# A change to a kernel

A Trainium2 kernel in raw Bass. Each change is traced through the code before it is run; then its result is given, and at the end why.

## The inputs

The reference program's inputs, by name, type and shape:

~~~text
L0_attn_a_x: float32 [16, 256, 128]
L0_attn_a_w_qkv: float32 [384, 128]
L0_attn_a_b_qkv: float32 [384]
L0_attn_a_w_out: float32 [128, 128]
L0_attn_a_b_out: float32 [128]
L0_attn_a_omega: float32 [2, 16, 8, 32]
L0_attn_a_quad_nodes: float32 [2]
L0_attn_a_quad_weights: float32 [2]
L0_attn_b_ln_g: float32 [128]
L0_attn_b_ln_b: float32 [128]
L0_attn_b_in_proj_w: float32 [512, 128]
L0_attn_b_conv_w: float32 [256, 1, 4]
L0_attn_b_conv_b: float32 [256]
L0_attn_b_x_proj_w: float32 [40, 256]
L0_attn_b_dt_proj_w: float32 [256, 8]
L0_attn_b_dt_proj_b: float32 [256]
L0_attn_b_A_log: float32 [256, 16]
L0_attn_b_D: float32 [256]
L0_attn_b_out_proj_w: float32 [128, 256]
L0_attn_b_glu_w: float32 [256, 128]
L0_attn_b_glu_b: float32 [256]
L0_ffn_w_gate: float32 [352, 128]
L0_ffn_w_up: float32 [352, 128]
L0_ffn_w_down: float32 [128, 352]
~~~

## The kernel

This version passes the check below. Parts that the changes do not touch are left out, as marked.

~~~python
from contextlib import ExitStack
import concourse.bass as bass
from concourse import mybir
ALU = mybir.AluOpType
ACT = mybir.ActivationFunctionType
AXIS = mybir.AxisListType
F32 = mybir.dt.float32
BF16 = mybir.dt.bfloat16
U32 = mybir.dt.uint32
P = 128
C = 128
BATCH, SEQ = 16, 256
SEQS = 2
TILES = SEQS * SEQ // P
TOK = SEQS * SEQ
GROUPS = BATCH // SEQS
HEADS, HD = 16, 8
NODES, FEAT = 2, 32
PAIRS = HEADS // 2
PH = NODES * FEAT
HALF = HEADS // 2
CE = HD + 1
CR = HALF * CE
CHUNKS = SEQ // P
HID = 352
# ... lines 26 to 28 left out
DT = INNER // P
SLOTS = SEQS * PAIRS
# ... lines 31 to 37 left out
QKV_BANKS = [2, 3, 1, 0]
assert SLOTS == STATES
class Group:
    def __init__(self, register, offset):
        self.register, self.offset = register, offset
# ... lines 43 to 45 left out
class Turn:
    def __init__(self, register, i):
        offset = 0 if register is not None else i
        self.new, self.mid, self.old = [Group(register, offset - k) for k in range(3)]
        self.has_new = i < GROUPS
        self.has_mid = 1 <= i <= GROUPS
        self.has_old = i >= 2
class Events:
    def __init__(self, sem, per_group, unit):
        self.sem, self.per_group, self.unit = sem, per_group, unit
    def at(self, group, n):
        return group.times(self.per_group * self.unit, (2 * self.per_group + n) * self.unit)
def build(nc, x_in, w_qkv_t, b_qkv, w_out_t, b_out, omega_t, nodes, weights, ln_g, ln_b, in_wx_t,
# ... lines 59 to 61 left out
    def sb(name, shape, dtype=F32):
        return ctx.enter_context(nc.sbuf_tensor(name, shape, dtype))
# ... lines 64 to 66 left out
    def events(name, per_group, unit=1):
        e = Events(sem(name), per_group, unit)
        every_event.append(e)
        return e
    with ctx:
        bank = ctx.enter_context(nc.psum_tensor("bank", [P, 8, 512], F32))
        ident = sb("ident", [P, P])
        causal = sb("causal", [P, P])
        stack_id = sb("stack_id", [PARTS * BC, BC])
        spread = sb("spread", [PARTS * BC, BC, P], BF16)
# ... lines 77 to 83 stand in the diff
        node = sb("node", [P, 1])
        root2s = sb("root2s", [P, 1])
        minus_s = sb("minus_s", [P, 1])
# ... lines 87 to 96 left out
        neg_a = sb("neg_a", [P, DT, STATES])
        dskip = sb("dskip", [P, DT])
        wmix = sb("wmix", [P, DT, C])
# ... lines 100 to 106 stand in the diff
        xa = sb("xa", [P, TILES, C])
        xab = sb("xab", [P, TILES, C])
        att = sb("att", [P, TILES, C])
# ... lines 110 to 112 left out
        qk = sb("qk", [P, TILES, 2 * C])
# ... lines 114 to 116 left out
        vext = sb("vext", [P, TILES, 2, HALF * (CR + CE)])
        znt = sb("znt", [P, SEQS, 2, SEQ])
# ... lines 119 to 123 left out
        ctx_t = sb("ctx_t", [CR, 2 * SEQ])
        rden = sb("rden", [P, CHUNKS * HEADS])
        x1 = sb("x1", [P, TILES, C])
        x2 = sb("x2", [P, TILES, C])
# ... lines 128 to 150 left out
        x3 = sb("x3", [P, TILES, C])
        x4 = sb("x4", [P, TILES, C])
        wnat = state[:].rearrange("p s k t -> p (s k t)")[:, 0:6 * P + HID]
        wround = read[:].rearrange("p s k t -> p (s k t)")[:, 0:6 * P + HID]
# ... lines 155 to 164 left out
        class Norm:
            def __init__(self, name):
                self.stats = sb(name + "_stats", [P, TILES, 6])
                self.mean_var = sb(name + "_mv", [P, TILES, 2])
                self.rstd = sb(name + "_rstd", [P, TILES])
                self.counted = events(name + "_counted", 1)
                self.var = events(name + "_var", 1)
                self.eps = events(name + "_eps", 1)
# ... lines 173 to 179 stand in the diff
                self.rounded = rounded[:, 0:n]
                self.magic = magic[:, 0:n]
        class Ffn:
            def __init__(self, name, first_bank):
                self.bank = first_bank
                self.norm = Norm(name + "_ln")
# ... lines 186 to 196 stand in the diff
                self.xt = events(name + "_xt", 1)
                self.gates_ps = events(name + "_gates_in_psum", 2)
# ... lines 199 to 204 stand in the diff
                self.ht_done = events(name + "_ht", 2)
                self.down_ps = events(name + "_down_in_psum", 2)
                self.result = events(name + "_result", 2)
# ... lines 208 to 210 left out
        ffn_a = Ffn("a_ffn", 0)
        ffn_b = Ffn("b_ffn", 4)
# ... lines 213 to 217 left out
        qkv_ps = events("a_qkv_in_psum", TILES)
        qk_done = events("a_qk_biased", TILES)
        v_done = events("a_v_biased", TILES)
# ... lines 221 to 265 left out
        parts_done = events("b_bc_parts", 1)
        dt_ps = events("b_dt_in_psum", DT)
        dt_abs_done = events("b_dt_abs", DT)
        dt_pos_done = events("b_dt_positive", DT)
# ... lines 270 to 272 left out
        dtu_done = events("b_dtu", 1)
# ... lines 274 to 308 left out
        def _(sp):
            def load(dst, src):
                sp.dma_start(dst, src).then_inc(loaded, 16)
                loaded_n[0] += 16
            for e in every_event:
                sp.sem_inc(e.sem, 2 * e.per_group * e.unit)
            load(wnat[:, 0:2 * P].rearrange("p (k c) -> p k c", k=2),
                 w_gate[0:2 * P].rearrange("(k p) c -> p k c", p=P))
            load(wnat[0:HID - 2 * P, 2 * P:3 * P], w_gate[2 * P:HID])
            load(wnat[:, 3 * P:5 * P].rearrange("p (k c) -> p k c", k=2),
                 w_up[0:2 * P].rearrange("(k p) c -> p k c", p=P))
# ... lines 320 to 326 stand in the diff
            for h in range(HEADS):
                load(omega[HD * h:HD * (h + 1), (h // 2) % 2, PH * (h % 2):PH * (h % 2 + 1)],
                     omega_t[HD * h:HD * (h + 1)])
            for k in range(P // FEAT):
                r = k % NODES
                load(node[FEAT * k:FEAT * (k + 1)], nodes[r:r + 1].partition_broadcast(FEAT))
                load(scale_f[FEAT * k:FEAT * (k + 1)], weights[r:r + 1].partition_broadcast(FEAT))
            load(lng[:], ln_g)
            load(lnb[:], ln_b)
            load(wxp[:], in_wx_t)
            load(convw[:], conv_w.rearrange("(k p) t -> p k t", p=P))
            load(convb[:], conv_b)
            load(wz[:], in_wz_t)
            for k in range(PARTS):
                load(wx[:, :, BC * k:BC * (k + 1)],
                     x_w_t[:, RANK:].rearrange("(k p) m -> p k m", p=P))
            load(wx[:, :, PARTS * BC:], x_w_t[:, 0:RANK].rearrange("(k p) m -> p k m", p=P))
            load(wdt[PARTS * BC:PARTS * BC + RANK], dt_w_t)
            load(bdt[:], dt_b)
            load(neg_a[:], a_log.rearrange("(k p) n -> p k n", p=P))
            load(dskip[:], d_skip)
            load(wmix[:], mix_out_t.rearrange("(k p) c -> p k c", p=P))
            load(wglu[:], glu_w_t)
            load(bglu[:], glu_b)
# ... lines 351 to 356 left out
            def store_out(group):
                sp.wait_ge(ffn_b.result.sem, ffn_b.result.at(group, 2))
                carry_wait(sp)
                sp.dma_start(tiles_of(out_tiles, group), x4[:]).then_inc(stored.sem, 16)
# ... lines 361 to 367 left out
            sp.wait_ge(stored.sem, stored.at(Group(None, GROUPS), 0))
        @block.gpsimd
# ... lines 370 to 376 stand in the diff
            pool.memset(decay[:, :, :, :, 0:1], 0.0).then_inc(built, 1)
            n += 2
            pool.wait_ge(built, n)
            pool.memset(vext[:].rearrange("p t g (h e) -> p (t g) h e", e=CR + CE)[
                :, :, :, HD:CE], 1.0).then_inc(built, 1)
# ... lines 382 to 398 left out
            pool.tensor_scalar(minus_s[:], node[:], -1.0, 0.0, ALU.mult, ALU.add).then_inc(built, 1)
# ... lines 400 to 403 left out
            pool.tensor_tensor(root2s[:], root2s[:], plus_half[:], ALU.pow).then_inc(built, 1)
            pool.tensor_tensor(scale_f[:], scale_f[:], plus_half[:], ALU.pow).then_inc(built, 1)
            n += 2
            pool.wait_ge(built, n)
            pool.tensor_scalar(scale_f[:], scale_f[:], 1.0 / FEAT, 0.0, ALU.mult, ALU.add
                               ).then_inc(built, 1)
            n += 1
            assert n == BUILT
            pool.wait_ge(built, n)
            def deviation(norm, group):
                pool.wait_ge(norm.var.sem, norm.var.at(group, 1))
                carry_wait(pool)
                pool.tensor_scalar(norm.rstd[:], norm.mean_var[:, :, 1], LN_EPS, 1.0,
                                               ALU.add, ALU.mult).then_inc(norm.eps.sem, 1)
                pool.wait_ge(norm.eps.sem, norm.eps.at(group, 1))
                pool.tensor_tensor(norm.rstd[:], norm.rstd[:], minus_half[:, 0:TILES],
# ... lines 420 to 425 stand in the diff
                    blocks(f.hq[:].rearrange("p t n -> p (t n)")),
                    blocks(q.rounded), across(q.scale[:], q.blocks), ALU.mult).then_inc(
# ... lines 428 to 436 left out
            def attention_rest(turn, k):
                new, mid = turn.new, turn.mid
                if turn.has_new and k == 0:
                    deviation(norm_a, new)
                if turn.has_mid and k == 2:
                    deviation(ffn_a.norm, mid)
                if turn.has_new and k == 3:
# ... lines 444 to 466 left out
            def mixer_rest(turn, k):
# ... lines 468 to 478 left out
                if turn.has_mid and k == 5:
                    pool.wait_ge(norm_o.normed.sem, norm_o.normed.at(mid, TILES))
                    pool.wait_ge(x3_done.sem, x3_done.at(old, 1))
                    pool.tensor_tensor(xskip[:], x2[:], skip[:], ALU.add).then_inc(
                        xskip_done.sem, 1)
                if turn.has_mid and k in (4, 5):
# ... lines 485 to 487 left out
                    for delay in range(1, TAPS):
# ... lines 489 to 492 left out
                        pool.tensor_tensor(total[:, :, delay:], total[:, :, delay:],
                                           tap[:, :, 0:SEQ - delay], ALU.add).then_inc(
# ... lines 495 to 507 left out
                if turn.has_mid and k == 9:
                    pool.wait_ge(mid2_done.sem, mid2_done.at(mid, 1))
                    pool.tensor_tensor(bc_rest[2 * BC:], bc_rest[2 * BC:], bc_parts[2 * BC:],
                                       ALU.subtract).then_inc(rest2_done.sem, 1)
                    pool.wait_ge(rest2_done.sem, rest2_done.at(mid, 1))
                    carry_wait(pool)
                    pool.tensor_copy(bc_parts[2 * BC:], bc_rest[2 * BC:]).then_inc(
                        parts_done.sem, 1)
                    pool.wait_ge(parts_done.sem, parts_done.at(mid, 1))
                if turn.has_mid and k == 13:
                    pool.wait_ge(dt_log_done.sem, dt_log_done.at(mid, 1))
                    pool.wait_ge(dt_pos_done.sem, dt_pos_done.at(mid, DT))
                    pool.tensor_tensor(dt[:], dt_abs[:], dt_pos[:], ALU.add).then_inc(
# ... lines 521 to 523 left out
                    pool.tensor_tensor(dtu[:], dt[:], u[:], ALU.mult).then_inc(dtu_done.sem, 1)
# ... lines 525 to 535 left out
        def _(act):
# ... lines 537 to 539 left out
            act.activation(wgate[:], bank[:, 0, 0:HID], ACT.Copy).then_inc(copied, 1)
            act.activation(wup[:], bank[:, 1, 0:HID], ACT.Copy).then_inc(copied, 1)
            act.activation(wdown[:, 0:2], bank[:, 2, 0:2 * P].rearrange("p (k c) -> p k c", c=P),
                           ACT.Copy, scale=0.5).then_inc(copied, 1)
# ... lines 544 to 552 left out
            def decay_in(gb, s):
                if s == 0:
                    act.wait_ge(dt_done.sem, dt_done.at(gb, 1))
                act.wait_ge(state_done.sem, state_done.at(gb, s - 1))
                for k in range(DT):
                    last = act.activation(
                        decay[:, s % 2, k, :, 1:],
                        dt[:, k].rearrange("p (b t) -> p b t", b=SEQS)[:, :, 1:], ACT.Exp,
                        scale=neg_a[:, k, s:s + 1])
                last.then_inc(decay_done.sem, 1)
            def c_out(gb, s):
                act.wait_ge(bc_ps.sem, bc_ps.at(gb, s + 1))
                act.wait_ge(read_done.sem, read_done.at(gb, s - 1))
                act.activation(c_row[:, s % 2], bank[:, 5], ACT.Copy).then_inc(c_row_done.sem, 1)
            def cross(ga, s):
                act.wait_ge(s_diag_done.sem, s_diag_done.at(ga, s + 1))
                act.wait_ge(ctx_ps.sem, ctx_ps.at(ga, max(s + 1 - S_BUFFERS, 0)))
                act.activation(s_sb[:, s % S_BUFFERS, :, P:SEQ], bank[:, 1:3, P:SEQ], ACT.Copy).then_inc(
                    s_cross_done.sem, 1)
            def context_t(group, b):
                act.wait_ge(ctx_ps.sem, ctx_ps.at(group, PAIRS * (b + 1)))
                act.wait_ge(ctx_tok_ps.sem, ctx_tok_ps.at(group, b))
                act.activation(ctx_t[:], bank[0:CR, 3], ACT.Copy).then_inc(ctx_t_done.sem, 1)
            def ffn_tanh(f, group, pair):
                act.wait_ge(f.gates_ps.sem, f.gates_ps.at(group, pair + 1))
                act.wait_ge(f.gu_used.sem, f.gu_used.at(group, pair))
                act.activation(f.tanh[:], bank[:, f.bank:f.bank + 2, 0:HID], ACT.Tanh, scale=0.5
                               ).then_inc(f.tanh_done.sem, 1)
            def ffn_ht(f, group, pair):
                act.wait_ge(f.ht_ps.sem, f.ht_ps.at(group, pair + 1))
                act.activation(
                    f.ht[:, :, 0:2], bank[:, f.bank:f.bank + 2, 0:2 * P].rearrange(
                        "p b (k t) -> p b k t", t=P), ACT.Copy)
                act.activation(f.ht[0:96, :, 2], bank[0:96, f.bank:f.bank + 2, 2 * P:3 * P],
                               ACT.Copy).then_inc(f.ht_done.sem, 1)
            def attention_rest(turn, k):
                new, mid = turn.new, turn.mid
                if turn.has_mid and k == 0:
                    act.wait_ge(att_t_ps.sem, att_t_ps.at(mid, 1))
                    act.activation(att_t[:], bank[:, 0], ACT.Copy).then_inc(att_t_done.sem, 1)
# ... lines 593 to 598 stand in the diff
                                   qk[:].rearrange("p t c -> p (t c)"), ACT.Square).then_inc(squared.sem, 1)
                if turn.has_mid and k == 5:
                    act.wait_ge(ffn_a.xt_ps.sem, ffn_a.xt_ps.at(mid, 1))
                    act.activation(ffn_a.xqt[:], bank[:, 0], ACT.Copy).then_inc(ffn_a.xt.sem, 1)
                if turn.has_mid and k in (6, 11):
                    ffn_tanh(ffn_a, mid, (k - 6) // 5)
                if turn.has_new and k == 7:
# ... lines 606 to 610 left out
                if turn.has_new and k == 12:
                    for b in range(SEQS):
                        act.wait_ge(znt_ps.sem, znt_ps.at(new, b + 1))
                        act.activation(
                            znt[:, b], bank[:, 3].rearrange("p (k t) -> p k t", k=2), ACT.Copy
                        ).then_inc(znt_done.sem, 1)
                if turn.has_mid and k in (9, 13):
                    ffn_ht(ffn_a, mid, (k - 9) // 4)
            def mixer_rest(turn, k):
# ... lines 620 to 651 left out
                if turn.has_mid and k == 7:
                    act.wait_ge(xdbl_ps.sem, xdbl_ps.at(mid, 1))
                    act.activation(xdbl[:], bank[0:PARTS * BC + RANK, 7], ACT.Copy).then_inc(
                        xdbl_done.sem, 1)
                if turn.has_mid and k in (10, 11):
# ... lines 657 to 660 left out
                    act.activation(dt_pos[:, c], bank[:, 7], ACT.Relu, bias=bdt[:, c:c + 1]
                                   ).then_inc(dt_pos_done.sem, 1)
# ... lines 663 to 669 left out
                if turn.has_old and k == 7:
                    act.wait_ge(ffn_b.xt_ps.sem, ffn_b.xt_ps.at(old, 1))
                    act.activation(ffn_b.xqt[:], bank[:, 6], ACT.Copy).then_inc(ffn_b.xt.sem, 1)
                if turn.has_old and k in (8, 12):
                    ffn_tanh(ffn_b, old, (k - 8) // 4)
# ... lines 675 to 683 stand in the diff
                    if turn.has_old and k + 1 < SLOTS:
                        decay_in(turn.old, k + 1)
                        c_out(turn.old, k + 1)
                    attention_rest(turn, k)
                if turn.has_new:
                    features_in(turn.new, 0)
                for k in range(SLOTS):
                    if turn.has_new and k + 1 < SLOTS:
                        features_in(turn.new, k + 1)
                    if turn.has_new:
                        if k == PAIRS + 1:
# ... lines 695 to 700 stand in the diff
            n = 0
            def step(instruction):
# ... lines 703 to 712 left out
            nb = (6 * P + HID) // FP4_BLOCK
            scale, inv = wscale[:, :, 0], wscale[:, :, 1]
            step(dve.tensor_reduce(scale, blocks(wq), AXIS.X, ALU.max, apply_absolute_value=True))
            step(dve.tensor_scalar(scale, scale, 1.0 / 6.0, 1e-12, ALU.mult, ALU.max))
            step(dve.reciprocal(inv, scale))
            step(dve.tensor_tensor(blocks(wq), blocks(wq), across(inv, nb), ALU.mult))
            step(dve.tensor_scalar(wround.bitcast(U32), wq.bitcast(U32), EXPONENT, None,
# ... lines 720 to 730 left out
            dve.wait_ge(built, BUILT)
# ... lines 732 to 740 left out
            def normalise(norm, group, src, dst):
                dve.wait_ge(norm.dev.sem, norm.dev.at(group, 1))
                for t in range(TILES):
                    dve.tensor_scalar(
                        dst[:, t], src[:, t], norm.mean_var[:, t, 0:1], norm.rstd[:, t:t + 1],
                        ALU.subtract, ALU.mult).then_inc(norm.normed.sem, 1)
            def round_start(f, group, q, values, guard, n):
                step = f.steps
                dve.tensor_reduce(q.scale[:], blocks(values), AXIS.X, ALU.max,
                                  apply_absolute_value=True).then_inc(step.sem, 1)
                dve.wait_ge(step.sem, step.at(group, n + 1))
                dve.tensor_scalar(q.scale[:], q.scale[:], 1.0 / 6.0, guard, ALU.mult, ALU.max
                                  ).then_inc(step.sem, 1)
                dve.wait_ge(step.sem, step.at(group, n + 2))
                dve.reciprocal(q.inv[:], q.scale[:]).then_inc(step.sem, 1)
                dve.wait_ge(step.sem, step.at(group, n + 3))
                dve.tensor_tensor(blocks(values), blocks(values), across(q.inv[:], q.blocks),
                                  ALU.mult).then_inc(step.sem, 1)
            def round_end(f, group, q, values, n):
                step = f.steps
                dve.wait_ge(step.sem, step.at(group, n + 4))
                dve.tensor_scalar(q.magic.bitcast(U32), values.bitcast(U32), EXPONENT, None,
                                  ALU.bitwise_and).then_inc(step.sem, 1)
                dve.wait_ge(step.sem, step.at(group, n + 5))
# ... lines 765 to 773 stand in the diff
                dve.wait_ge(f.norm.normed.sem, f.norm.normed.at(group, TILES))
# ... lines 775 to 781 stand in the diff
                                      f.xq_done.sem, 1)
            def hidden_start(f, group, pair):
                dve.wait_ge(f.tanh_done.sem, f.tanh_done.at(group, pair + 1))
# ... lines 785 to 801 stand in the diff
                dve.tensor_tensor(
                    dst[:, tiles], bank[:, f.bank + 2, 0:2 * C].rearrange("p (t c) -> p t c", c=C),
                    x_src[:, tiles], ALU.add).then_inc(f.result.sem, 1)
# ... lines 805 to 814 left out
            def drive(gb, s):
                dve.wait_ge(bc_ps.sem, bc_ps.at(gb, s + 1))
                dve.wait_ge(read_done.sem, read_done.at(gb, s - 1))
                dve.tensor_tensor(
                    state[:, s % 2], dtu[:], bank[:, 4].unsqueeze(1).broadcast_to([P, DT, TOK]),
                    ALU.mult).then_inc(drive_done.sem, 1)
            def scan(gb, s):
                dve.wait_ge(decay_done.sem, decay_done.at(gb, s + 1))
                dve.wait_ge(drive_done.sem, drive_done.at(gb, s + 1))
                dve.tensor_tensor_scan(
                    state[:, s % 2].rearrange("p k t -> p (k t)"),
                    decay[:, s % 2].rearrange("p k b t -> p (k b t)"),
                    state[:, s % 2].rearrange("p k t -> p (k t)"), 0.0, ALU.mult, ALU.add).then_inc(
                        state_done.sem, 1)
# ... lines 829 to 836 left out
            def attention_out(ga, b):
                dve.wait_ge(ctx_tok_ps.sem, ctx_tok_ps.at(ga, b + 1))
                o = bank[:, 3, 0:CHUNKS * HEADS * (HD + 1)].rearrange("p (h e) -> p h e", e=HD + 1)
                dve.tensor_scalar(rden[:], o[:, :, HD], 1e-6, None, ALU.max
                                  ).then_inc(den_steps.sem, 1)
                dve.wait_ge(den_steps.sem, den_steps.at(ga, 2 * b + 1))
                dve.reciprocal(rden[:], rden[:]).then_inc(den_steps.sem, 1)
                dve.wait_ge(den_steps.sem, den_steps.at(ga, 2 * b + 2))
                dve.tensor_tensor(
# ... lines 846 to 860 stand in the diff
                    dve.wait_ge(x_loaded.sem, x_loaded.at(new, 1))
                    statistics(norm_a, new, xa)
                if turn.has_new and k == 1:
                    dve.wait_ge(att_t_ps.sem, att_t_ps.at(mid, 1))
                    normalise(norm_a, new, xa, xn_a)
                if turn.has_mid and k == 2:
                    dve.wait_ge(proj_out_ps.sem, proj_out_ps.at(mid, 1))
                    dve.wait_ge(residual.sem, residual.at(mid, 1))
                    dve.tensor_tensor(x1[:], bank[:, 1].rearrange("p (t c) -> p t c", c=C),
                                      xab[:], ALU.add).then_inc(x1_done.sem, 1)
                    dve.wait_ge(x1_done.sem, x1_done.at(mid, 1))
                    statistics(ffn_a.norm, mid, x1)
# ... lines 873 to 881 stand in the diff
                    dve.wait_ge(squared.sem, squared.at(new, 1))
                    dve.tensor_reduce(
                        sumsq_qk[:], qk_sq[:].rearrange("p k (h d) -> p (k h) d", d=HD), AXIS.X,
                        ALU.add).then_inc(sumsq.sem, 1)
# ... lines 886 to 888 left out
                if turn.has_mid and k in (7, 11):
                    hidden_start(ffn_a, mid, (k - 7) // 4)
                if turn.has_mid and k in (8, 12):
                    hidden_end(ffn_a, mid, (k - 8) // 4)
                if turn.has_new and k == 10:
                    dve.wait_ge(rnorm_done.sem, rnorm_done.at(new, 1))
                    for b in range(SEQS):
                        rows = slice(CHUNKS * b, CHUNKS * (b + 1))
                        cols = slice(CHUNKS * 2 * HEADS * b, CHUNKS * 2 * HEADS * (b + 1))
                        v = qk[:, rows].rearrange("p t (h d) -> p (t h) d", d=HD)
                        dve.tensor_tensor(
                            v, v, rnorm[:, cols].unsqueeze(2).broadcast_to(
                                [P, CHUNKS * 2 * HEADS, HD]), ALU.mult).then_inc(zn_done.sem, 1)
# ... lines 902 to 904 left out
                if turn.has_mid and k == 15:
                    dve.wait_ge(ffn_a.result.sem, ffn_a.result.at(mid, 2))
                    statistics(norm_o, mid, x2)
            def mixer_rest(turn, k):
# ... lines 909 to 921 left out
                if turn.has_old and k == 3:
# ... lines 923 to 926 left out
                    dve.scalar_tensor_tensor(glu_t[:], bank[:, 6], bglu[:, 0:1], gate_t[:],
                                             ALU.add, ALU.mult).then_inc(glu_done.sem, 1)
                if turn.has_old and k == 4:
                    dve.wait_ge(glu_tok_ps.sem, glu_tok_ps.at(old, 1))
                    dve.wait_ge(xskip_done.sem, xskip_done.at(old, 1))
                    dve.tensor_tensor(x3[:], bank[:, 6].rearrange("p (t c) -> p t c", c=C),
                                      xskip[:], ALU.add).then_inc(x3_done.sem, 1)
                    dve.wait_ge(x3_done.sem, x3_done.at(old, 1))
                    statistics(ffn_b.norm, old, x3)
                if turn.has_mid and k == 6:
                    for c in range(DT):
                        dve.wait_ge(tanh_z_done.sem, tanh_z_done.at(mid, c + 1))
                        dve.scalar_tensor_tensor(silu_z[:, c], tanh_z[:, c], 1.0, bank[:, 4 + c],
                                                 ALU.add, ALU.mult).then_inc(silu_z_done.sem, 1)
                    for c in range(DT):
                        dve.wait_ge(half_x_done.sem, half_x_done.at(mid, c + 1))
                        dve.wait_ge(tanh_x_done.sem, tanh_x_done.at(mid, c + 1))
                        dve.scalar_tensor_tensor(u[:, c], tanh_x[:, c], 1.0, half_x[:, c],
                                                 ALU.add, ALU.mult).then_inc(u_done.sem, 1)
                if turn.has_old and k == 5:
                    ffn_normalise(ffn_b, old, x3)
                    ffn_input_start(ffn_b, old)
                if turn.has_old and k == 6:
                    ffn_input_end(ffn_b, old)
                if turn.has_old and k in (9, 13):
# ... lines 952 to 971 stand in the diff
                for k in range(SLOTS):
                    if turn.has_new:
                        if k + 1 < SLOTS:
                            features(turn.new, k + 1)
                        mask(turn.new, k)
# ... lines 977 to 982 stand in the diff
            pe.wait_ge(built, BUILT)
            pe.wait_ge(derived, DERIVED)
# ... lines 985 to 999 left out
            def project(ga, s):
                b, j = divmod(s, PAIRS)
                pe.wait_ge(znt_done.sem, znt_done.at(ga, b + 1))
                pe.wait_ge(sq_done.sem, sq_done.at(ga, s))
                rows = slice(32 * (j // 2), 32 * (j // 2 + 1))
                pe.matmul(bank[:, 0], omega[rows, j % 2], znt[rows, b], start=True,
                          stop=True).then_inc(proj_ps.sem, 1)
# ... lines 1007 to 1018 left out
            def context(ga, s, heads):
# ... lines 1020 to 1024 left out
                for h in heads:
# ... lines 1026 to 1028 left out
                    pe.matmul(o, vext[:, CHUNKS * b, half, columns], s_sb[:, s % S_BUFFERS, h, 0:SEQ],
                              start=(head == 0), stop=False)
                    last = pe.matmul(o[:, P:], vext[:, CHUNKS * b + 1, half, columns],
# ... lines 1032 to 1035 left out
            def context_by_token(group, b):
                pe.wait_ge(ctx_t_done.sem, ctx_t_done.at(group, b + 1))
                for k in range(CHUNKS):
                    for half in range(2):
                        last = pe.transpose(
                            bank[:, 3, CR * (2 * k + half):CR * (2 * k + half + 1)],
                            ctx_t[:, SEQ * half + P * k:SEQ * half + P * (k + 1)],
                            ident[0:CR, 0:CR])
                last.then_inc(ctx_tok_ps.sem, 1)
            def spread_bc(gb, s):
                pe.wait_ge(drive_done.sem, drive_done.at(gb, s))
                pe.wait_ge(c_row_done.sem, c_row_done.at(gb, s))
                pe.matmul(bank[:, 4], spread[:, s], bc_parts[:], start=True, stop=True)
# ... lines 1049 to 1054 stand in the diff
                                     start=(s == 0), stop=(s == STATES - 1))
                last.then_inc(y_ps.sem, 1)
            def gates(f, group, pair):
                for t in range(2):
                    tile = f.xqt[:, (2 * pair + t) * P:(2 * pair + t + 1) * P]
                    last = pe.matmul(bank[:, f.bank + t, 0:HID], tile, wgate[:], start=True,
                                     stop=True)
                last.then_inc(f.gates_ps.sem, 1)
            def ups(f, group, pair):
                pe.wait_ge(f.result.sem, f.result.at(group, pair))
                for t in range(2):
                    tile = f.xqt[:, (2 * pair + t) * P:(2 * pair + t + 1) * P]
                    last = pe.matmul(bank[:, f.bank + 2 + t, 0:HID], tile, wup[:], start=True,
                                     stop=True)
                last.then_inc(f.gu_ps.sem, 1)
            def hidden_t(f, group, pair):
                pe.wait_ge(f.hq_done.sem, f.hq_done.at(group, pair + 1))
# ... lines 1072 to 1076 left out
            def down(f, group, pair):
                pe.wait_ge(f.ht_done.sem, f.ht_done.at(group, pair + 1))
                for t in range(2):
                    for k, (c0, size) in enumerate(HCH):
                        last = pe.matmul(bank[:, f.bank + 2, t * C:(t + 1) * C],
# ... lines 1082 to 1084 left out
            def attention_rest(turn, k):
                new, mid = turn.new, turn.mid
                if turn.has_mid and k == 0:
                    pe.wait_ge(att_done.sem, att_done.at(mid, SEQS))
                    transpose_tiles(bank[:, 0], att).then_inc(att_t_ps.sem, 1)
                if turn.has_mid and k == 1:
                    pe.wait_ge(att_t_done.sem, att_t_done.at(mid, 1))
                    for t in range(TILES):
                        last = pe.matmul(bank[:, 1, t * C:(t + 1) * C], att_t[:, t * P:(t + 1) * P],
                                         wout[:], start=True, stop=True)
                    last.then_inc(proj_out_ps.sem, 1)
                if turn.has_new and k == 2:
                    pe.wait_ge(norm_a.normed.sem, norm_a.normed.at(new, TILES))
                    transpose_tiles(bank[:, 0], xn_a).then_inc(xnt_ps.sem, 1)
                if turn.has_new and k == 3:
                    pe.wait_ge(xnt.sem, xnt.at(new, 1))
# ... lines 1101 to 1108 stand in the diff
                    pe.wait_ge(ffn_a.xq_done.sem, ffn_a.xq_done.at(mid, 1))
                    transpose_tiles(bank[:, 0], ffn_a.xq[:].rearrange(
                        "p (t c) -> p t c", c=C)).then_inc(ffn_a.xt_ps.sem, 1)
                if turn.has_mid and k == 6:
                    pe.wait_ge(ffn_a.xt.sem, ffn_a.xt.at(mid, 1))
                    gates(ffn_a, mid, 0)
                    ups(ffn_a, mid, 0)
                if turn.has_mid and k in (9, 13):
                    hidden_t(ffn_a, mid, (k - 9) // 4)
                if turn.has_mid and k in (10, 14):
                    down(ffn_a, mid, (k - 10) // 4)
                if turn.has_mid and k == 10:
                    gates(ffn_a, mid, 1)
                if turn.has_mid and k == 11:
                    ups(ffn_a, mid, 1)
                if turn.has_new and k == 12:
                    pe.wait_ge(ffn_a.gu_used.sem, ffn_a.gu_used.at(mid, 2))
                    for b in range(SEQS):
# ... lines 1127 to 1134 left out
            def mixer_rest(turn, k):
# ... lines 1136 to 1146 left out
                if turn.has_old and k == 2:
                    pe.wait_ge(gelu_done.sem, gelu_done.at(old, 1))
                    pe.matmul(bank[:, 6], wglu[:, 0:C], mix_t[:], start=True, stop=True)
                    pe.matmul(bank[:, 7], wglu[:, C:], mix_t[:], start=True, stop=True).then_inc(
# ... lines 1151 to 1172 left out
                if turn.has_mid and k in (10, 11):
                    c = k - 10
                    pe.wait_ge(xdbl_done.sem, xdbl_done.at(mid, 1))
                    pe.wait_ge(ffn_b.gu_used.sem, ffn_b.gu_used.at(old, 1))
                    pe.wait_ge(dt_pos_done.sem, dt_pos_done.at(mid, c))
                    pe.matmul(bank[:, 7], wdt[96:96 + RANK, c * P:(c + 1) * P],
                              xdbl[96:96 + RANK], start=True, stop=True).then_inc(dt_ps.sem, 1)
                if turn.has_old and k == 7:
                    pe.wait_ge(ffn_b.xq_done.sem, ffn_b.xq_done.at(old, 1))
                    transpose_tiles(bank[:, 6], ffn_b.xq[:].rearrange(
                        "p (t c) -> p t c", c=C)).then_inc(ffn_b.xt_ps.sem, 1)
                if turn.has_old and k == 8:
                    pe.wait_ge(ffn_b.xt.sem, ffn_b.xt.at(old, 1))
# ... lines 1186 to 1188 left out
                    gates(ffn_b, old, 0)
                    ups(ffn_b, old, 0)
                if turn.has_old and k in (11, 15):
                    hidden_t(ffn_b, old, (k - 11) // 4)
                if turn.has_old and k == 12:
                    down(ffn_b, old, 0)
                if turn.has_old and k == 12:
                    if turn.has_mid:
                        pe.wait_ge(dt_pos_done.sem, dt_pos_done.at(mid, DT))
                    gates(ffn_b, old, 1)
# ... lines 1199 to 1210 stand in the diff
                    if turn.has_old:
                        if k + 1 < SLOTS:
                            spread_bc(old, k + 1)
# ... lines 1214 to 1224 stand in the diff
                            project(new, k + 1)
                        if k > 1:
                            context(new, k - 2, [0])
                        scores(new, k, [0])
                        if k > 1:
                            context(new, k - 2, [1])
                        scores(new, k, [1])
# ... lines 1232 to 1237 stand in the diff
                if turn.has_old:
                    down(ffn_b, old, 1)
            turns(pe, body)
def blocks(values):
# ... lines 1242 to 1248 stand in the diff
    import concourse.bacc as bacc
    from concourse.bass_utils import run_bass_kernel_spmd
    nc = bacc.Bacc("TRN2", target_bir_lowering=False, num_devices=1)
    a = {k: np.asarray(v) for k, v in inputs.items()}
    A, B, F = "L0_attn_a_", "L0_attn_b_", "L0_ffn_"
    def columns(v):
        return v.reshape(-1, P).T
# ... lines 1256 to 1262 stand in the diff
        "nodes": a[A + "quad_nodes"],
        "weights": a[A + "quad_weights"],
        "ln_g": columns(a[B + "ln_g"]),
# ... lines 1266 to 1291 left out
~~~

## The check

Each version is built for the chip and then run in the instruction-level simulator with its race detector on. The run must end, and the outputs must be finite and agree with the reference within bounds. A version can fail by a data race, a semaphore race, a deadlock, NaN or inf, wrong values, a read of memory that it has not written, or a refusal by the build. The simulator fills memory that was never written with NaN and refuses most reads of bytes that still belong to an earlier tile.

## Change 1, to the kernel above

~~~diff
--- before.py
+++ after.py
@@ -77,7 +77,8 @@
         minus_half = sb("minus_half", [P, P])
         plus_half = sb("plus_half", [P, 1])
         wqkv = sb("wqkv", [P, 3 * C])
-        bqkv = sb("bqkv", [P, 3 * C])
+        bqkv = sb("bqkv", [1, 3 * C])
+        ones = sb("ones", [1, P])
         wout = sb("wout", [P, C])
         bout = sb("bout", [P, C])
         omega = sb("omega", [P, 2, P])
@@ -100,7 +101,6 @@
         wglu = sb("wglu", [P, 2 * C])
         bglu = sb("bglu", [P, 2])
         wscale = sb("wscale", [P, (6 * P + HID) // FP4_BLOCK, 2])
-        magic = sb("magic", [P, 2 * HID])
         wgate = sb("wgate", [P, HID])
         wup = sb("wup", [P, HID])
         wdown = sb("wdown", [P, 3, C])
@@ -173,7 +173,7 @@
                 self.dev = events(name + "_rstd_ready", 1)
                 self.normed = events(name + "_normed", TILES)
         class Quant:
-            def __init__(self, name, n, rounded):
+            def __init__(self, name, n, rounded, magic):
                 self.n, self.blocks = n, n // FP4_BLOCK
                 self.scale = sb(name + "_scale", [P, self.blocks])
                 self.inv = sb(name + "_inv", [P, self.blocks])
@@ -186,11 +186,12 @@
                 self.xq = sb(name + "_xq", [P, TILES * C])
                 self.xqt = sb(name + "_xqt", [P, TOK])
                 rounded = sb(name + "_rounded", [P, 2 * HID])
-                self.quant_x = Quant(name + "_qx", TILES * C, rounded)
+                magic = sb(name + "_magic", [P, 2 * HID])
+                self.quant_x = Quant(name + "_qx", TILES * C, rounded, magic)
                 self.tanh = self.h = self.hq = sb(name + "_h", [P, 2, HID])
                 self.ht = sb(name + "_ht", [P, 2, 3, P])
-                self.quant_h = Quant(name + "_qh", 2 * HID, rounded)
-                self.steps = events(name + "_vector_steps", 7 + 2 * 8)
+                self.quant_h = Quant(name + "_qh", 2 * HID, rounded, magic)
+                self.steps = events(name + "_vector_steps", 7 + 2 * 7)
                 self.x_rounded = events(name + "_x_rounded", 1)
                 self.xq_done = events(name + "_xq", 1)
                 self.xt_ps = events(name + "_xt_in_psum", 1)
@@ -199,6 +200,7 @@
                 self.gu_ps = events(name + "_gate_up_in_psum", 2)
                 self.tanh_done = events(name + "_tanh", 2)
                 self.gu_used = events(name + "_gate_up_used", 2)
+                self.h_lifted = events(name + "_h_plus_magic", 2)
                 self.h_rounded = events(name + "_h_rounded", 2)
                 self.hq_done = events(name + "_hq", 2)
                 self.ht_ps = events(name + "_ht_in_psum", 2)
@@ -320,7 +322,7 @@
             load(wnat[0:HID - 2 * P, 5 * P:6 * P], w_up[2 * P:HID])
             load(wnat[:, 6 * P:], w_down)
             load(wqkv[:], w_qkv_t)
-            load(bqkv[:], b_qkv.partition_broadcast(P))
+            load(bqkv[:], b_qkv)
             load(wout[:], w_out_t)
             load(bout[:], b_out.partition_broadcast(P))
             sp.wait_ge(cleared, 3)
@@ -370,7 +372,7 @@
         def _(pool):
             n = 0
             for tile, value in ((ident, 0.0), (causal, 1.0), (stack_id, 0.0), (minus_half, -0.5),
-                                (plus_half, 0.5)):
+                                (plus_half, 0.5), (ones, 1.0)):
                 pool.memset(tile[:], value).then_inc(built, 1)
                 n += 1
             pool.memset(vext[:], 0.0).then_inc(built, 1)
@@ -420,6 +422,9 @@
                                                ALU.pow).then_inc(norm.dev.sem, 1)
             def scale_hidden(f, group, pair):
                 q = f.quant_h
+                pool.wait_ge(f.h_lifted.sem, f.h_lifted.at(group, pair + 1))
+                pool.tensor_tensor(q.rounded, q.rounded, q.magic, ALU.subtract).then_inc(
+                    f.h_rounded.sem, 1)
                 pool.wait_ge(f.h_rounded.sem, f.h_rounded.at(group, pair + 1))
                 pool.wait_ge(f.ht_ps.sem, f.ht_ps.at(group, pair))
                 pool.tensor_tensor(
@@ -593,6 +598,16 @@
                 if turn.has_new and k == 2:
                     act.wait_ge(xnt_ps.sem, xnt_ps.at(new, 1))
                     act.activation(xnt_a[:], bank[:, 0], ACT.Copy).then_inc(xnt.sem, 1)
+                if turn.has_new and k == 4:
+                    for t in range(TILES):
+                        act.wait_ge(qkv_ps.sem, qkv_ps.at(new, t + 1))
+                        act.activation(qk[:, t], bank[:, QKV_BANKS[t], 0:2 * C], ACT.Copy
+                                       ).then_inc(qk_done.sem, 1)
+                        act.activation(
+                            vext[:, t].rearrange("p g (h e) -> p g h e", e=CR + CE)[:, :, :, 0:HD],
+                            bank[:, QKV_BANKS[t], 2 * C:3 * C].rearrange(
+                                "p (g h d) -> p g h d", g=2, d=HD), ACT.Copy).then_inc(
+                                    v_done.sem, 1)
                 if turn.has_new and k == 5:
                     act.wait_ge(qk_done.sem, qk_done.at(new, TILES))
                     act.activation(qk_sq[:].rearrange("p k t -> p (k t)"),
@@ -675,9 +690,6 @@
                 if turn.has_old and k in (11, 15):
                     ffn_ht(ffn_b, old, (k - 11) // 4)
             def body(turn):
-                if turn.has_old:
-                    decay_in(turn.old, 0)
-                    c_out(turn.old, 0)
                 if turn.has_mid:
                     context_t(turn.mid, 1)
                 for k in range(SLOTS):
@@ -695,6 +707,9 @@
                             context_t(turn.new, 0)
                         cross(turn.new, k)
                     mixer_rest(turn, k)
+                if turn.has_mid:
+                    decay_in(turn.mid, 0)
+                    c_out(turn.mid, 0)
             turns(act, body)
         @block.vector
         def _(dve):
@@ -765,9 +780,7 @@
                 dve.tensor_scalar(q.magic, q.magic, 1.0, ROUND, ALU.max, ALU.mult
                                   ).then_inc(step.sem, 1)
                 dve.wait_ge(step.sem, step.at(group, n + 6))
-                dve.tensor_tensor(q.rounded, values, q.magic, ALU.add).then_inc(step.sem, 1)
-                dve.wait_ge(step.sem, step.at(group, n + 7))
-                return dve.tensor_tensor(q.rounded, q.rounded, q.magic, ALU.subtract)
+                return dve.tensor_tensor(q.rounded, values, q.magic, ALU.add)
             def ffn_normalise(f, group, src):
                 normalise(f.norm, group, src, f.xq[:].rearrange("p (t c) -> p t c", c=C))
             def ffn_input_start(f, group):
@@ -775,7 +788,10 @@
                 round_start(f, group, f.quant_x, f.xq[:], 1e-12, 0)
             def ffn_input_end(f, group):
                 q = f.quant_x
-                round_end(f, group, q, f.xq[:], 0).then_inc(f.x_rounded.sem, 1)
+                round_end(f, group, q, f.xq[:], 0).then_inc(f.steps.sem, 1)
+                dve.wait_ge(f.steps.sem, f.steps.at(group, 7))
+                dve.tensor_tensor(q.rounded, q.rounded, q.magic, ALU.subtract).then_inc(
+                    f.x_rounded.sem, 1)
                 dve.wait_ge(f.x_rounded.sem, f.x_rounded.at(group, 1))
                 dve.tensor_tensor(blocks(f.xq[:]), blocks(q.rounded),
                                   across(q.scale[:], q.blocks), ALU.mult).then_inc(
@@ -785,17 +801,17 @@
                 dve.scalar_tensor_tensor(
                     f.h[:], f.tanh[:], 1.0, bank[:, f.bank:f.bank + 2, 0:HID], ALU.add,
                     ALU.mult).then_inc(f.steps.sem, 1)
-                dve.wait_ge(f.steps.sem, f.steps.at(group, 7 + 8 * pair + 1))
+                dve.wait_ge(f.steps.sem, f.steps.at(group, 7 + 7 * pair + 1))
                 dve.wait_ge(f.gu_ps.sem, f.gu_ps.at(group, pair + 1))
                 dve.tensor_tensor(f.h[:], f.h[:], bank[:, f.bank + 2:f.bank + 4, 0:HID], ALU.mult
                                   ).then_inc(f.gu_used.sem, 1)
                 dve.wait_ge(f.gu_used.sem, f.gu_used.at(group, pair + 1))
                 dve.wait_ge(f.hq_done.sem, f.hq_done.at(group, pair))
                 round_start(f, group, f.quant_h, f.h[:].rearrange("p t n -> p (t n)"), 2e-12,
-                            8 + 8 * pair)
+                            8 + 7 * pair)
             def hidden_end(f, group, pair):
-                round_end(f, group, f.quant_h, f.h[:].rearrange("p t n -> p (t n)"), 8 + 8 * pair
-                          ).then_inc(f.h_rounded.sem, 1)
+                round_end(f, group, f.quant_h, f.h[:].rearrange("p t n -> p (t n)"), 8 + 7 * pair
+                          ).then_inc(f.h_lifted.sem, 1)
             def ffn_result(f, group, pair, x_src, dst):
                 dve.wait_ge(f.down_ps.sem, f.down_ps.at(group, pair + 1))
                 tiles = slice(2 * pair, 2 * pair + 2)
@@ -846,15 +862,6 @@
                     att[:, CHUNKS * b:CHUNKS * (b + 1)].rearrange("p k (h d) -> p (k h) d", d=HD),
                     o[:, :, 0:HD], rden[:].unsqueeze(2).broadcast_to([P, CHUNKS * HEADS, HD]),
                     ALU.mult).then_inc(att_done.sem, 1)
-            def biased(group, t):
-                dve.wait_ge(qkv_ps.sem, qkv_ps.at(group, t + 1))
-                dve.tensor_tensor(qk[:, t], bank[:, QKV_BANKS[t], 0:2 * C], bqkv[:, 0:2 * C],
-                                  ALU.add).then_inc(qk_done.sem, 1)
-                dve.tensor_tensor(
-                    vext[:, t].rearrange("p g (h e) -> p g h e", e=CR + CE)[:, :, :, 0:HD],
-                    bank[:, QKV_BANKS[t], 2 * C:3 * C].rearrange("p (g h d) -> p g h d", g=2, d=HD),
-                    bqkv[:, 2 * C:].rearrange("p (g h d) -> p g h d", g=2, d=HD), ALU.add
-                ).then_inc(v_done.sem, 1)
             def attention_rest(turn, k):
                 new, mid = turn.new, turn.mid
                 if turn.has_new and k == 0:
@@ -873,9 +880,6 @@
                 if turn.has_mid and k == 3:
                     ffn_normalise(ffn_a, mid, x1)
                     ffn_input_start(ffn_a, mid)
-                if turn.has_new and k == 4:
-                    for t in range(TILES):
-                        biased(new, t)
                 if turn.has_mid and k == 4:
                     ffn_input_end(ffn_a, mid)
                 if turn.has_new and k == 6:
@@ -952,20 +956,17 @@
                     hidden_start(ffn_b, old, (k - 9) // 4)
                 if turn.has_old and k in (10, 14):
                     hidden_end(ffn_b, old, (k - 10) // 4)
-                if turn.has_old and k in (12, 15):
+                if turn.has_old and k == 12:
                     dve.wait_ge(stored.sem, stored.at(old, 0))
-                    ffn_result(ffn_b, old, (k - 12) // 3, x3, x4)
+                    ffn_result(ffn_b, old, 0, x3, x4)
             def body(turn):
-                if turn.has_old:
-                    dve.wait_ge(dtu_done.sem, dtu_done.at(turn.old, 1))
-                    drive(turn.old, 0)
-                    scan(turn.old, 0)
-                if turn.has_mid:
-                    attention_out(turn.mid, SEQS - 1)
                 for k in range(SLOTS):
-                    if turn.has_old and k + 1 < SLOTS:
-                        drive(turn.old, k + 1)
-                        scan(turn.old, k + 1)
+                    if turn.has_old:
+                        scan(turn.old, k)
+                        if k + 1 < SLOTS:
+                            drive(turn.old, k + 1)
+                    if turn.has_mid and k == 0:
+                        attention_out(turn.mid, SEQS - 1)
                     attention_rest(turn, k)
                 if turn.has_new:
                     features(turn.new, 0)
@@ -977,6 +978,11 @@
                         if k == PAIRS + 1:
                             attention_out(turn.new, 0)
                     mixer_rest(turn, k)
+                if turn.has_mid:
+                    dve.wait_ge(dtu_done.sem, dtu_done.at(turn.mid, 1))
+                    drive(turn.mid, 0)
+                if turn.has_old:
+                    ffn_result(ffn_b, turn.old, 1, x3, x4)
             turns(dve, body)
         @block.tensor
         def _(pe):
@@ -1049,6 +1055,9 @@
                 pe.matmul(bank[:, 5], spread[:, STATES + s], bc_parts[:], start=True,
                                    stop=True).then_inc(bc_ps.sem, 1)
             def sum_states(gb, s):
+                if s == 0:
+                    pe.wait_ge(ffn_b.result.sem, ffn_b.result.at(gb, 0))
+                    pe.wait_ge(dt_pos_done.sem, dt_pos_done.at(gb, DT))
                 pe.wait_ge(read_done.sem, read_done.at(gb, s + 1))
                 for k in range(DT):
                     last = pe.matmul(bank[:, 6 + k], ident[:], read[:, s % 2, k],
@@ -1101,8 +1110,10 @@
                     for t in range(TILES):
                         if QKV_BANKS[t] == 1:
                             pe.wait_ge(x1_done.sem, x1_done.at(mid, 1))
+                        pe.matmul(bank[:, QKV_BANKS[t], 0:3 * C], ones[:], bqkv[:], start=True,
+                                  stop=False)
                         pe.matmul(bank[:, QKV_BANKS[t], 0:3 * C], xnt_a[:, t * P:(t + 1) * P],
-                                  wqkv[:], start=True, stop=True).then_inc(qkv_ps.sem, 1)
+                                  wqkv[:], start=False, stop=True).then_inc(qkv_ps.sem, 1)
                 if turn.has_new and k == 5:
                     pe.wait_ge(v_done.sem, v_done.at(new, TILES))
                 if turn.has_mid and k == 5:
@@ -1199,12 +1210,7 @@
                 if turn.has_old and k == 13:
                     ups(ffn_b, old, 1)
             def body(turn):
-                new, old = turn.new, turn.old
-                if turn.has_old:
-                    pe.wait_ge(parts_done.sem, parts_done.at(old, 1))
-                    pe.wait_ge(dt_pos_done.sem, dt_pos_done.at(old, DT))
-                    pe.wait_ge(ffn_b.result.sem, ffn_b.result.at(old, 0))
-                    spread_bc(old, 0)
+                new, mid, old = turn.new, turn.mid, turn.old
                 if turn.has_mid:
                     context_by_token(turn.mid, 1)
                 for k in range(SLOTS):
@@ -1214,11 +1220,11 @@
                         if k > 0:
                             sum_states(old, k - 1)
                     attention_rest(turn, k)
+                if turn.has_new:
+                    project(new, 0)
                 if turn.has_old:
                     sum_states(old, STATES - 1)
-                if turn.has_new:
-                    pe.wait_ge(ffn_a.result.sem, ffn_a.result.at(new, 0))
-                    project(new, 0)
+                pe.wait_ge(ffn_a.result.sem, ffn_a.result.at(new, 0))
                 for k in range(SLOTS):
                     if turn.has_new:
                         if k + 1 < SLOTS:
@@ -1232,6 +1238,10 @@
                         if k == PAIRS + 1:
                             context_by_token(new, 0)
                     mixer_rest(turn, k)
+                if turn.has_mid:
+                    pe.wait_ge(parts_done.sem, parts_done.at(mid, 1))
+                    pe.wait_ge(ffn_b.ht_done.sem, ffn_b.ht_done.at(old, 2))
+                    spread_bc(mid, 0)
                 if turn.has_new:
                     context(new, SLOTS - 2, [0, 1])
                     context(new, SLOTS - 1, [0, 1])
@@ -1242,7 +1252,7 @@
     return values.rearrange("p (b e) -> p b e", e=FP4_BLOCK)
 def across(scales, n):
     return scales.unsqueeze(2).broadcast_to([P, n, FP4_BLOCK])
-BUILT = 8 + 2 + 3 + 1 + 3 + 2 + 1
+BUILT = 9 + 2 + 3 + 1 + 3 + 2 + 1
 DERIVED = 9
 def kernel(**inputs):
     import numpy as np
@@ -1256,7 +1266,7 @@
     layout = {
         "x": a[A + "x"],
         "w_qkv_t": a[A + "w_qkv"].T,
-        "b_qkv": a[A + "b_qkv"],
+        "b_qkv": a[A + "b_qkv"][None],
         "w_out_t": a[A + "w_out"].T,
         "b_out": a[A + "b_out"],
         "omega_t": a[A + "omega"].transpose(1, 2, 0, 3).reshape(HEADS * HD, NODES * FEAT),
~~~

### Trace

1. Hunks in order.
 - `bqkv` becomes [1, 384], `ones` [1, 128] is added, and the shared `magic` goes. Each `Ffn` gets its own `magic` of 2816 bytes.
 - `steps` becomes 7 + 2*7, and `h_lifted` (2 per group) is added.
 - The load of `bqkv` changes. Pool sets `ones`, and BUILT goes 8 to 9 in its first term.
 - Pool `scale_hidden` gains the subtract.
 - ACT copies QKV out of banks 2, 3, 1, 0, replacing DVE `biased`.
 - ACT moves `decay_in`/`c_out` of slot 0 to the end of the previous turn.
 - DVE drops the hidden subtract, renumbers steps, moves `drive(.,0)` to the turn's end, and moves `ffn_result(.,1)` to the end.
 - PE: `sum_states` gains two waits, bias matmuls are added, `spread_bc(mid,0)` goes to the turn's end, and `project(new,0)` moves up. The `ffn_a.result` wait leaves its `has_new` guard.
 - Host: `b_qkv` gets a leading axis.

2. `ones` and `bqkv`. The memset loop now covers six tiles and BUILT rises by one, matching `assert n == BUILT`. PE has `pe.wait_ge(built, BUILT)` and `pe.wait_ge(derived, DERIVED)`. The load is [1, 384] to [1, 384]. Space grows by 512 + 2816 = 3328 bytes per partition, and the total cannot be formed from the printed lines.

3. Bias matmul. K = 1, M = 128, N = 384, which is 1536 bytes in one bank. `start=True` clears the bank's bits, and the second matmul with `start=False` adds. The Trainium skill's PSUM page says the first clears its whole bank over the written quadrants and the next accumulates. Each tile has its own bank, so no group disturbs another. The bank 1 wait on `x1_done` stands before the bias matmul. Bank 0 is covered by the wait on `xnt`.

4. ACT copies of QKV. Each waits `qkv_ps.at(new, t+1)`. Is `vext` still being read by the previous group's `context`? Those matmuls precede the QKV matmuls on PE, and the TensorE page says matmuls complete in program order, so `qkv_ps` covers them. The next ACT step waits `qk_done.at(new, TILES)` before `Square`.

5. Step counts. For x: `round_start` gives 1 to 4, `round_end` 5 and 6, its returned add 7, and then comes a wait for 7. For hidden pair 0: h is 8, then 9 to 12, 13 and 14. For pair 1: the wait is at 7+7+1 = 15, then 16 to 21. The total of 21 equals 7 + 2*7.

6. Pool's subtract. Could DVE overwrite `magic` or `rounded` while Pool reads them? Pair 1 waits `hq_done.at(group, 1)` in `hidden_start`, before `round_end` writes. The next group's x input in `ffn_a` follows DVE's wait on `ffn_a.result` at k = 15, and that chain runs `hq_done`, `hidden_t`, `ht_done`, `down`, result. In `ffn_b` the final `ffn_result` waits `down_ps` in the same way. Pool itself waits `h_rounded` before the multiply. The two Ffns have separate `magic` tiles, so they do not meet.

7. Slot 0 at the turn's end. PE waits `parts_done.at(mid,1)` and `ffn_b.ht_done.at(old,2)`, then writes banks 4 and 5. The ht data of `ffn_b` sat in exactly those banks and ACT has copied it out. `down(ffn_b, old, 1)` then uses bank 6. DVE `drive(mid,0)` needs `bc_ps`, which comes before `down` on PE, so `ffn_result` behind it does not form a cycle. Next turn `scan(old,0)` waits for decay and drive, and PE `spread_bc(old,1)` waits `drive_done.at(old,1)`, already issued. `sum_states(old,0)` writes banks 6 and 7 after `ffn_b.result.at(gb,0)` and `dt_pos_done`. At i = 1, old = -1: `ht_done.at(-1,2)` = -2 + 4 + 2 = 4, the value that SP preloads.

8. `project(new,0)` before the result wait. It writes bank 0. The last users there are `hidden_t` pair 1 of `ffn_a` and ACT's copy, and `down` pair 1 at k = 14 already waited `ht_done.at(mid,2)`. Bank 2, which holds down, is not touched by `project`. `scores` follow the wait.

9. The unguarded wait. The new line is `pe.wait_ge(ffn_a.result.sem, ffn_a.result.at(new, 0))`, at body level. Before, it stood under `if turn.has_new:`. Events: per_group 2, unit 1, preload 4. `at(group, 0)` = 2*group + 4.
 - i = 0: 4, met by the preload.
 - i = 1: 6, met by group 0's `has_mid` results? At i = 1 mid = 0 adds two in its attention half, giving 6: met.
 - i = 5: new = 5, threshold 14; groups 0 to 4 give 4 + 10 = 14: met.
 - i = 8: new = 8, threshold 20; groups 0 to 7 give 20: met.
 - i = 9: new = 9, threshold 22.

10. Does turn 9 exist, and can 22 be reached? GROUPS is 8. `has_old` is i >= 2 with old = i - 2, so group 7 is finished only at i = 9. SP's last wait `stored.at(Group(None, GROUPS), 0)` requires all eight stores. `has_mid` is `1 <= i <= GROUPS`, so at i = 9 no `ffn_a` result is produced. The semaphore ends at 20. The bodies of `times` and `turns` (lines 43 to 45 and others) are left out. Their use with absolute GROUPS in the final `stored` wait, and the preload of two groups, fit only a count that grows by per_group each turn. A register turn gives the same number as a constant one.

11. Effect. At i = 9 PE stops before the second half, with `mixer_rest` of group 7 behind it. The GLU matmuls at k = 2 never issue, DVE waits for them at k = 3, no `ffn_b.result` for group 7 appears, and SP's last store waits for ever.

12. Weighing. The counts, `magic` sharing, bank reuse and moved slot 0 work all close on waits that are present. The wait for 22 on a semaphore that stops at 20 is met on no schedule. The residual doubt is the left-out `times` and `turns`. The forecast is a hang in the last turn.

Verdict before the run: it deadlocks (chance of passing: 6 in 100).

### Result

The version deadlocked.

~~~text
DeadlockException: Deadlock detected!
simulate(): machine quiescent with 10 timeline(s) still parked — deadlock:
  The program has branches, so an instruction said to be still to come may never run.
  Core 0: PE is stuck at I-5604 (EventSemaphore, just before kernel.py:1152): a_ffn_result (Sem143) is 20 and must be >= 22. Everything found on this core that adds to it has run; DVE I-3340 (TensorTensor, kernel.py:818) is the last in program order.
  Core 0: ACT is stuck at I-1945 (Activation, kernel.py:638): b_mix_in_psum (Sem235) is 9 and must be >= 10. PE I-5607 (Matmult, kernel.py:1152) would add 1, but comes 2 instructions after I-5604, where PE is stuck.
  Core 0: SP is stuck at I-297 (EventSemaphore, just before kernel.py:362): b_ffn_result (Sem164) is 18 and must be >= 20. DVE I-3638 (TensorTensor, kernel.py:818) would add 1, but comes 38 instructions after I-3576, where DVE is stuck; 1 more instruction would add to it.
  Core 0: DVE is stuck at I-3576 (TensorScalarPtr, kernel.py:928): b_gate_tanh (Sem238) is 9 and must be >= 10. ACT I-1947 (Activation, kernel.py:645) would add 1, but comes 1 instruction after I-1945, where ACT is stuck.
  Core 0:
~~~

## Trying a fix

Steps 9 to 11 found this fault. The message shows PE at I-5604 with a_ffn_result (Sem143) at 20, needing 22; ACT, DVE and SP are stuck behind it. The repair has to restore the has_new guard on that wait, as only project and scores need it.

~~~diff
--- before.py
+++ after.py
@@ -1225,5 +1225,6 @@
                 if turn.has_old:
                     sum_states(old, STATES - 1)
-                pe.wait_ge(ffn_a.result.sem, ffn_a.result.at(new, 0))
+                if turn.has_new:
+                    pe.wait_ge(ffn_a.result.sem, ffn_a.result.at(new, 0))
                 for k in range(SLOTS):
                     if turn.has_new:
~~~

With the guard, turns 8 and 9 skip the wait, so PE reaches mixer_rest of group 7 and the last two results bring b_ffn_result from 18 to 20. Turns with a new group keep the wait before scores and after the early project. No count or space total changes. The risk left is a race or wrong value that the hang hid in the last turn, or in the left-out lines; the other moved work closes on printed waits, so a pass is likely. Chance of passing: 91 in 100.

The patched version passed the check.

The run confirms that the guard lets the last turn finish and that the rest of the change passes with it; the patched version was not run on a chip. The patch cures the fault, takes back only the removal of the guard and adds no order. The cause's "only project and scores need it" is too wide: `project(new, 0)` stands before the wait, and `project` writes only bank 0, while the down result lies in bank 2.

## Why change 1 failed

A wait needs a value that its increments can reach; the rule comes from the code and the message. Before the change the wait stood under `if turn.has_new:`, so its last threshold was that of new = 7, 2*7 + 4 = 18, which groups 0 to 6 supply. A chip would also hang, since the Trainium skill's page on debugging hangs names unsatisfiable semaphore waits as a cause; this was not run.

The trace in hindsight. Steps 9 and 10 decided it, and step 11 followed the hang to SP's last store. Step 10 rested on the left-out bodies of `times` and `turns`; the message settles that doubt, since it gives the threshold and the final value that the steps computed. The patched version keeps everything else in the change, so the remaining accesses met no objection in that run. That settles nothing about them on a chip.

To carry over. When a wait is moved out of a guard in a software-pipelined loop, compute its threshold for the draining turns and compare it with the last value the producers, under their own guards, can reach.
